# A change to a kernel

A Trainium2 kernel in raw Bass. Each change is traced through the code before it is run; then its result is given, and at the end why.

## The inputs

The reference program's inputs, by name, type and shape:

~~~text
x: float32 [2048, 256]
adj: float32 [2048, 2048]
L0_gnn_W1: float32 [256, 256]
L0_gnn_b1: float32 [256]
L0_gnn_W3: float32 [256, 256]
L0_gnn_b3: float32 [256]
L0_gnn_Wf: float32 [256, 256]
L0_gnn_bf: float32 [256]
L0_ffn_gate_w: float32 [256, 8]
L0_ffn_W1: float32 [8, 256, 1024]
L0_ffn_W2: float32 [8, 1024, 256]
L0_ffn_W3: float32 [8, 256, 1024]
~~~

## The kernel

This version passes the check below. Parts that the changes do not touch are left out, as marked.

~~~python
import concourse.bass as bass
from concourse import mybir
from concourse.alu_op_type import AluOpType as ALU
from contextlib import ExitStack
F32 = mybir.dt.float32
F32R = mybir.dt.float32r
BF16 = mybir.dt.bfloat16
I32 = mybir.dt.int32
U32 = mybir.dt.uint32
ACT = mybir.ActivationFunctionType
AX = mybir.AxisListType
def gnn_and_routed_ffn(nc, x, adj, W1, b1, W3, b3, Wf, bf, gate_w, EW1, EW2, EW3, out):
    P = nc.NUM_PARTITIONS
    N, D = x.shape
    E, _, H = EW1.shape
    KD = D // P
    KH = H // P
    NT = N // P
    CT = 4
    NC = NT // CT
    CW = CT * P
    TOPK = 2
    TILES = (TOPK * N + E * (P - 1)) // P
    EPS = 1e-5
# ... lines 25 to 33 stand in the diff
            return ctx.enter_context(nc.semaphore(name))
        KB = 1024
        arena = ctx.enter_context(nc.sbuf_tensor("arena", [P, 202 * KB // 4], F32))
        base = 16512
        def at(name, shape, dtype, kb):
            return nc.alloc_sbuf_tensor_at(name, shape, dtype, offset=base + int(kb * KB))
# ... lines 40 to 42 left out
        z2 = at("z2", [P, NT - CT, D], F32, 160)
        W1s = at("W1s", [P, 2, KD, D], F32R, 172)
        aT = at("aT", [P, 2, KD, CW], F32R, 176)
        x_res = at("x_res", [P, CT, D], F32, 160)
# ... lines 47 to 54 stand in the diff
        hT = at("hT", [P, 2, KD, CW], F32, 176)
        hTs = at("hTs", [P, 2, KD, CW], F32R, 176)
        hTf = at("hTf", [P, 2, KD, CW], F32, 176)
# ... lines 58 to 64 stand in the diff
        ew = at("ew", [P, 2 * EWS], F32R, 24)
        xg = at("xg", [P, TILES, D], F32, 120)
        heT = at("heT", [P, 2, KH, P], F32R, 160)
        he = at("he", [P, H], F32, 168)
# ... lines 69 to 72 left out
        def sb(name, shape, dt):
            return ctx.enter_context(nc.sbuf_tensor(name, shape, dt))
        ident = sb("ident", [P, P], F32)
        iota = sb("iota", [P, P], F32)
# ... lines 77 to 83 left out
        pcol = sb("pcol", [P, 1], F32)
        idx = sb("idx", [P, TILES], I32)
        wt = sb("wt", [P, TILES], F32)
        idx_st = sb("idx_st", [P, YR, 1], I32)
        used = [0]
        def cut(*shape):
            n = 1
            for s in shape:
                n *= s
            v = route[:, used[0]:used[0] + n]
            used[0] += n
            if len(shape) == 1:
                return v
            names = " ".join("abcd"[:len(shape)])
            return v.rearrange(f"p ({names}) -> p {names}", **dict(zip("abcd", shape)))
# ... lines 99 to 103 left out
        ix8 = cut(CT, E).bitcast(U32)
        oh = cut(2, CT, E)
        ohpos = cut(2, CT, E)
        idxf = cut(2, CT)
# ... lines 108 to 142 stand in the diff
        sel_p = bank[1][:, 0:TILES]
# ... lines 144 to 155 stand in the diff
        xe_p = bank[7]
        s_const = sem("s_const")
        s_zero = sem("s_zero")
        s_x = [sem(f"s_x_in{g}") for g in range(NC)]
# ... lines 160 to 171 left out
        s_a = sem("s_aT_hi")
# ... lines 173 to 179 left out
        s_lo = sem("s_ring_lo")
        s_adjT = sem("s_adjT")
        s_mm = sem("s_adj_products")
# ... lines 183 to 196 left out
        s_bf = sem("s_bf_parts")
        s_dlt = sem("s_gap")
        s_idxf = sem("s_choices")
# ... lines 200 to 212 stand in the diff
        s_slots = sem("s_slots")
        s_raw = [sem(f"s_raw{i}") for i in range(3)]
        s_ew = sem("s_expert_w")
        s_xg = [sem(f"s_xg{i}") for i in range(YR)]
# ... lines 217 to 225 left out
        s_helo = sem("s_heT_lo")
        s_yp = sem("s_y_psum")
# ... lines 228 to 236 stand in the diff
            return isinstance(v, int)
        def expert_load(sp, e, n):
# ... lines 239 to 241 left out
            sp.dma_start(w_raw[:, n, :].rearrange("p (k d) -> p k d", k=k), one).then_inc(s_raw[n], 16)
        def ew_part(buf, n, lo):
            o = buf * EWS
            if n == 2:
                return ew[:, o + 8 * H + 2 * H * lo:o + 8 * H + 2 * H * (lo + 1)]
            v = ew[:, o + 4 * H * lo:o + 4 * H * (lo + 1)].rearrange("p (k d) -> p k d", k=KD)
            return v[:, :, n * H:(n + 1) * H]
        def raw_part(n):
            raw = w_raw[:, n, :]
            return raw if n == 2 else raw.rearrange("p (k d) -> p k d", k=KD)
# ... lines 252 to 257 stand in the diff
                with engine.If(fill == buf + 1):
                    third(e + 1, buf, n)
        @block.sync
        def _(sp):
            xv = x.rearrange("(t p) d -> p t d", p=P)
            adj_rows = adj.rearrange("(t p) n -> t p n", p=P)
            def x_load(g):
                sp.dma_start(x_in[:, CT * g:CT * (g + 1), :], xv[:, CT * g:CT * (g + 1), :]).then_inc(s_x[g], 16)
            def weight_load(i, w, done):
                sp.dma_start(Wg[:, i, :, :], w.rearrange("(k p) d -> p k d", p=P)).then_inc(done, 16)
            x_load(0)
            weight_load(0, W1, s_w1)
            for t in range(NT):
                if t >= 2:
                    sp.wait_ge(s_adj[t % 2], 16 * (t // 2))
                if CT <= t < CT + NC - 1:
                    x_load(t - CT + 1)
                if t == CT + NC:
# ... lines 276 to 280 left out
                    for i in range(2):
                        sp.dma_start(bf_in[i:i + 1, :], bf.rearrange("(o d) -> o d", o=1)).then_inc(s_w, 16)
                    sp.dma_start(gw[:, :, :], gate_w.rearrange("(k p) e -> p k e", p=P)).then_inc(s_w, 16)
                if t == NT - 2:
                    sp.wait_ge(s_zlo, NT)
                sp.dma_start(adj_s[:, t, :], adj_rows[t, :, :]).then_inc(s_adj[t % 2], 16)
            def residual(c):
                sp.dma_start(x_res[:, :, :], xv[:, CT * c:CT * (c + 1), :]).then_inc(s_xres, 16)
            sp.wait_ge(s_zlo, NT + CT)
# ... lines 290 to 292 left out
            for c in range(NC):
                sp.wait_ge(s_x1, CT * (c + 1))
                sp.dma_start(ov[:, CT * c:CT * (c + 1), :], x1[:, :, :]).then_inc(s_x1st, 16)
                sp.wait_ge(s_xn1, CT * (c + 1))
                sp.dma_start(tv[:, CT * c:CT * (c + 1), :], xn1[:, :, :]).then_inc(s_xn1st, 16)
                if c + 1 < NC:
                    sp.wait_ge(s_xn1st, 16 * (c + 1))
                    sp.wait_ge(s_xtp, CT * (c + 1))
                    residual(c + 1)
                if c == 0:
                    for n in range(3):
                        expert_load(sp, 0, n)
                if c == NC - 2:
# ... lines 306 to 311 stand in the diff
                    expert_load(sp, e, n)
        @block.gpsimd
        def _(pool):
            own = [0]
            def settle(ins):
                own[0] += 1
                ins.then_inc(s_pool, 1)
                pool.wait_ge(s_pool, own[0])
            settle(nc.gpsimd.memset(ident[:, :], 0.0))
            nc.gpsimd.affine_select(out=ident[:, :], in_=ident[:, :], compare_op=ALU.not_equal, fill=1.0, base=0,
                                    pattern=[[-1, P]], channel_multiplier=1).then_inc(s_const, 1)
            nc.gpsimd.memset(zero_rows[:, :], 0.0).then_inc(s_const, 1)
            settle(nc.gpsimd.memset(ones_b[:, :], 1.0))
            settle(nc.gpsimd.affine_select(out=tri[:, :], in_=ones_b[:, :], compare_op=ALU.is_gt, fill=0.0, base=0,
                                           pattern=[[1, P]], channel_multiplier=-1))
            nc.gpsimd.iota(iota[:, :], pattern=[[1, P]], base=0, channel_multiplier=0,
# ... lines 328 to 334 stand in the diff
            settle(nc.gpsimd.affine_select(out=eq_q[:, :], in_=eq_q[:, :], compare_op=ALU.is_ge, fill=0.0, base=0,
                                           pattern=[[-NT, E]], channel_multiplier=1))
            settle(nc.gpsimd.affine_select(out=eq_q[:, :], in_=eq_q[:, :], compare_op=ALU.is_ge, fill=0.0,
                                           base=NT - 1, pattern=[[NT, E]], channel_multiplier=-1)
                   )
            settle(nc.gpsimd.tensor_copy(kq[:, :], pcol[:, :]))
            for e in range(1, E):
                m = nc.gpsimd.tensor_scalar(wt[:, 0:1], pcol[:, :], float(NT * e), float(-NT), ALU.is_ge, ALU.mult)
                settle(m)
                last = nc.gpsimd.tensor_tensor(kq[:, :], kq[:, :], wt[:, 0:1], ALU.add)
# ... lines 345 to 369 stand in the diff
                    out=xg[:, j, :], out_offset=None, in_=table[:, :],
                    in_offset=bass.IndirectOffsetOnAxis(ap=idx[:, j:j + 1], axis=0),
                    bounds_check=N + P - 1).then_inc(s_xg[j % YR], 16)
            def wait_now(which, value):
                pool.wait_ge(which, value)
# ... lines 375 to 395 stand in the diff
        @block.scalar
        def _(act):
# ... lines 398 to 400 left out
            def x_hi(g):
                act.wait_ge(s_xn, g + 1)
                nc.scalar.copy(Z[:, 0, CT * g:CT * (g + 1), :], x_in[:, CT * g:CT * (g + 1), :]).then_inc(s_zhi, CT)
            def hi_of_block(s):
                layer, c, jb = s // S1, s % S1 // NT, s % NT
                blk = adj_s[:, CT * c:CT * (c + 1), jb * P:(jb + 1) * P]
                dst = ring[:, s % RING, 0, :].rearrange("p (i n) -> p i n", i=CT)
                if s >= RING:
                    act.wait_ge(s_mm, s - RING + 1)
                if layer == 0:
                    act.wait_ge(s_tp, s + 1)
                    src = tp[s % 2][:, :].rearrange("p (i n) -> p i n", i=CT)
                    nc.scalar.copy(dst, src).then_inc(s_hi, 1)
                    nc.scalar.copy(blk, src).then_inc(s_adjT, 1)
                else:
                    nc.scalar.copy(dst, blk).then_inc(s_hi, 1)
            def a_hi(c, f):
# ... lines 418 to 423 stand in the diff
                nc.scalar.copy(aT[:, 0, f, :], acc[c % 2][f][:, :]).then_inc(s_a, 1)
            def hidden1(c, f):
                act.wait_ge(s_hp, KD * (c + 1))
                for out_f in (hTs[:, 0, f, :], hTf[:, 1, f, :]):
                    last = nc.scalar.activation(out_f, sm[f][:, :], ACT.Relu, bias=bT[:, 0, f:f + 1])
                last.then_inc(s_h1, 1)
            def hidden2(c):
                act.wait_ge(s_mm, S1 + NT * (c + 1))
# ... lines 432 to 439 left out
            def z_hi(t):
                if t >= NT - CT:
                    act.wait_ge(s_z2p, t + 1)
                    act.wait_ge(s_mm, S1)
                    nc.scalar.copy(Z[:, 0, t, :], sm[t % 2][:, 0:D]).then_inc(s_zhi, 1)
                    return
                act.wait_ge(s_z2, t + 1)
                act.wait_ge(s_mm, S1 - NT + t + 1)
                nc.scalar.copy(Z[:, 0, t, :], z2[:, t, :]).then_inc(s_zhi, 1)
            def token_work(c, k):
# ... lines 450 to 457 left out
                if k in (10, 11):
                    for i in (2 * k - 20, 2 * k - 19):
                        act.wait_ge(s_xtp, CT * c + i + 1)
                        nc.scalar.copy(xT[:, i, :, :],
                                       token_bank(c, i)[:, 0:D].rearrange("p (k n) -> p k n", k=KD)).then_inc(s_xt, 1)
# ... lines 463 to 476 stand in the diff
                layer, c, jb = s // S1, s % S1 // NT, s % NT
                if s == S1:
                    act.wait_ge(s_adjT, S1)
# ... lines 480 to 483 left out
                    x_hi(1 + s // CT)
                if s == CT:
# ... lines 486 to 506 stand in the diff
                token_work(NC - 1, k)
            act.wait_ge(s_exp, NC)
            nc.scalar.activation(dlt[:, :], ex[:, :], ACT.Silu).then_inc(s_alone, 1)
            def xe_hi(j):
# ... lines 511 to 513 left out
                nc.scalar.copy(xeT[:, 0, :, :], xe_p[:, 0:D].rearrange("p (k n) -> p k n", k=KD)).then_inc(s_xehi, 1)
            def y_out(j, u):
                act.wait_ge(s_yp, j + 1)
                if not static(j) or j >= YR:
                    act.wait_ge(s_sc, 16 * (j - YR + 1))
                nc.scalar.copy(idx_st[:, u, :], idx[:, bass.ds(j, 1)])
                nc.scalar.activation(y_st[:, u, :], y_p[:, 0:D], ACT.Copy,
                                     scale=wt[:, bass.ds(j, 1)]).then_inc(s_y, 1)
            def third_hi(e, buf, n):
                act.wait_ge(s_raw[n], 16 * (e + 1))
                nc.scalar.copy(ew_part(buf, n, 0), raw_part(n)).then_inc(s_whi, 1)
            def tile(j, u, plan=None):
# ... lines 526 to 531 stand in the diff
                    nc.scalar.activation(sil[:, h, :], up_p[h][:, :], ACT.Silu).then_inc(s_sil, 1)
                if not (static(j) and j == TILES - 1):
                    xe_hi(j + 1)
                if not (static(j) and j == 0):
# ... lines 536 to 540 left out
            def guarded(j, u):
                with nc.scalar.If(total > j):
                    plan = plan_of(nc.scalar, j)
                    tile(j, u, plan)
                    refill(nc.scalar, plan, 2, third_hi)
                    act.sem_inc(s_alone, 1)
                with nc.scalar.If(total == j):
                    y_out(j - 1, (u - 1) % YR)
# ... lines 549 to 555 stand in the diff
                refill(nc.scalar, plan, 2, third_hi)
            total = nc.scalar.value_load(te_i[0:1, TILES + 1:TILES + 2], min_val=E, max_val=TILES)
            with act.Fori(1, TILES // YR) as i:
# ... lines 559 to 563 left out
        def _(dve):
            own = [0]
            def settle(ins):
                own[0] += 1
                ins.then_inc(s_dve, 1)
                dve.wait_ge(s_dve, own[0])
# ... lines 570 to 573 left out
            def spread():
# ... lines 575 to 577 left out
                nc.vector.tensor_scalar(mv[:, :, 1], mv[:, :, 1], EPS, None, ALU.add).then_inc(s_var, 1)
# ... lines 579 to 581 left out
            def x_norm(g, part):
# ... lines 583 to 594 left out
                if part == 3:
                    dve.wait_ge(s_zhi, CT * (g + 1))
                    tiles = slice(CT * g, CT * (g + 1))
                    nc.vector.tensor_tensor(Z[:, 1, tiles, :], x_in[:, tiles, :], Z[:, 0, tiles, :].bitcast(F32),
                                            ALU.subtract).then_inc(s_zlo, CT)
            def lo_of_block(s):
                layer, c, jb = s // S1, s % S1 // NT, s % NT
# ... lines 602 to 606 left out
                lo = ring[:, s % RING, 1, :].rearrange("p (i n) -> p i n", i=CT)
                src = adj_s[:, CT * c:CT * (c + 1), jb * P:(jb + 1) * P]
                nc.vector.tensor_tensor(lo, src, hi, ALU.subtract).then_inc(s_lo, 1)
            def z_lo(t):
                dve.wait_ge(s_zhi, NT + t + 1)
                src = sm[t % 2][:, 0:D] if t >= NT - CT else z2[:, t, :]
                nc.vector.tensor_tensor(Z[:, 1, t, :], src, Z[:, 0, t, :].bitcast(F32),
                                        ALU.subtract).then_inc(s_zlo, 1)
            def a_lo(c, f):
                dve.wait_ge(s_a, KD * c + f + 1)
                nc.vector.tensor_tensor(aT[:, 1, f, :], acc[c % 2][f][:, :], aT[:, 0, f, :].bitcast(F32),
                                        ALU.subtract).then_inc(s_alo, 1)
            def h_lo(c):
                dve.wait_ge(s_h1, KD * (c + 1))
                nc.vector.tensor_tensor(hTs[:, 1, :, :], hTf[:, 1, :, :], hTs[:, 0, :, :].bitcast(F32),
                                        ALU.subtract).then_inc(s_hlo, 1)
# ... lines 623 to 632 left out
            def tile_counts(n):
                tq = tmp_j[:, 0:2 * E].rearrange("p (a e) -> p a e", a=2)
                if n == 0:
                    dve.wait_ge(s_cnt, 1)
                    mark(nc.vector.tensor_scalar(cnt_i[:, :], cnt_p, float(P - 1), None, ALU.add))
                    mark(nc.vector.memset(end[:, :], 1.0))
                if n == 1:
                    marked()
                    mark(nc.vector.tensor_scalar(cnt_i[:, :], cnt_i[:, :], P.bit_length() - 1, None,
                                                 ALU.logical_shift_right))
                if n == 2:
                    marked()
                    settle(nc.vector.tensor_copy(cnt[:, :], cnt_i[:, :]))
                    mark(nc.vector.tensor_scalar(tl[:, 1, :], cnt[:, :], 1.0, None, ALU.max))
                if n == 3:
                    marked()
                    settle(nc.vector.tensor_tensor_scan(cnt[:, :], end[:, :], tl[:, 1, :], 0.0, ALU.mult, ALU.add))
                    mark(nc.vector.tensor_copy(end[:, :], cnt[:, :]))
                if n == 4:
                    marked()
                    settle(nc.vector.tensor_tensor(tl[:, 0, :], end[:, :], tl[:, 1, :], ALU.subtract))
                    for a in range(2):
                        mark(nc.vector.tensor_tensor(tq[:, a, :], tl[:, a, :], eq_q[:, :], ALU.mult))
                if n == 5:
                    marked()
                    mark(nc.vector.tensor_reduce(sq[:, :], tq, AX.X, ALU.add))
                if n == 6:
                    marked()
                    mark(nc.vector.tensor_scalar(sq[:, 0:1], sq[:, 0:1], kq[:, :], 1.0, ALU.add, ALU.add))
                    mark(nc.vector.tensor_tensor(sq[:, 1:2], kq[:, :], sq[:, 1:2], ALU.is_lt))
# ... lines 663 to 686 stand in the diff
                    dve.wait_ge(s_th, CT * c + i + 1)
                    dve.wait_ge(s_xres, 16 * (c + 1))
                    nc.vector.tensor_tensor(x1[:, i, :], x1[:, i, :], x_res[:, i, :], ALU.add).then_inc(s_x1, 1)
# ... lines 690 to 697 left out
                if k in (8, 9):
                    for i in (2 * k - 16, 2 * k - 15):
                        nc.vector.tensor_scalar(xn1[:, i, :], x1[:, i, :], mv[:, i, 0:1], rstd[:, i:i + 1],
                                                ALU.subtract, ALU.mult).then_inc(s_xn1, 1)
                if k == NT - 2:
# ... lines 703 to 710 left out
                    nc.vector.tensor_tensor(dlt[:, :], m8[:, :, 1], m8[:, :, 0], ALU.subtract).then_inc(s_dlt, 1)
                    nc.vector.tensor_copy(idxf[:, :, :], ix8[:, :, 0:2].rearrange("p i k -> p k i")).then_inc(s_idxf, 1)
# ... lines 713 to 726 left out
                if k == SLOTS[c]:
                    dve.wait_ge(s_pos, c + 1)
                    for k2 in range(2):
                        last = nc.vector.tensor_tensor(ohpos[:, k2, :, :], oh[:, k2, :, :],
                                                       pos_p.rearrange("p (i e) -> p i e", e=E), ALU.mult)
# ... lines 732 to 756 stand in the diff
                nc.vector.tensor_scalar(one_rows[:, :], iota[0:2, :], 0.0, 1.0, ALU.mult, ALU.add)
                nc.vector.tensor_scalar(sign, pcol[0:2, :], -2.0, 1.0, ALU.mult, ALU.add)
                settle(nc.vector.tensor_copy(bf_hi[:, :], bf_in[:, :]))
# ... lines 760 to 765 stand in the diff
                if part == 0:
                    dve.wait_ge(s_w1, 16)
                    settle(nc.vector.tensor_copy(W1s[:, 0, :, :], Wg[:, 0, :, :]))
                    nc.vector.tensor_tensor(W1s[:, 1, :, :], Wg[:, 0, :, :], W1s[:, 0, :, :].bitcast(F32),
                                            ALU.subtract).then_inc(s_w1s, 1)
            x_norm(1, 0)
            for s in range(2 * S1):
                layer, c, jb = s // S1, s % S1 // NT, s % NT
                if s == S1:
                    dve.wait_ge(s_adjT, S1)
# ... lines 776 to 778 left out
                if s == NT - 5:
                    dve.wait_ge(s_const, 4)
                    split_bf()
                if s == NT - 3:
                    settle(nc.vector.tensor_copy(W3s[:, 0, :, :], Wg[:, 1, :, :]))
                    nc.vector.tensor_tensor(W3s[:, 1, :, :], Wg[:, 1, :, :], W3s[:, 0, :, :].bitcast(F32),
# ... lines 785 to 796 stand in the diff
                                z_lo(t)
                if layer == 0 and c == NC - 1 and 2 <= jb < NT - CT + 2:
                    z_lo(jb - 2)
                if layer == 1 and c >= 2:
# ... lines 801 to 818 stand in the diff
            cmp = tmp_j[0:1, 16:16 + TU * (E - 1)].rearrange("p (j e) -> p j e", e=E - 1)
            te, use, fill, wk_t = (tmp_j[0:1, 700 + TU * a:700 + TU * (a + 1)] for a in range(4))
# ... lines 821 to 842 left out
            def row_copy(j, u, i):
# ... lines 844 to 846 left out
                nc.vector.tensor_copy(xs[:, :], xg[:, bass.ds(j, 1), :].rearrange("p o d -> p (o d)")).then_inc(s_xs, 1)
            def xe_lo(j):
                dve.wait_ge(s_xehi, j + 1)
# ... lines 850 to 856 stand in the diff
                if not (static(j) and j == TILES - 1):
# ... lines 858 to 863 stand in the diff
                        dve.wait_ge(s_hep, 2 * j)
                    nc.vector.tensor_tensor(he[:, h * HW:(h + 1) * HW], sil[:, h, :], up_p[2 + h][:, :],
                                            ALU.mult).then_inc(s_he, 1)
                if not (static(j) and j == TILES - 1):
# ... lines 868 to 873 stand in the diff
                                            heT_p[h][:, :].rearrange("p (k n) -> p k n", k=CT),
                                            heT[:, 0, CT * h:CT * (h + 1), :].bitcast(F32),
                                            ALU.subtract).then_inc(s_helo, 1)
            def guarded(j, u, i):
                with nc.vector.If(total > j):
                    plan = plan_of(nc.vector, j)
                    tile(j, u, i, plan)
                    refill(nc.vector, plan, 2, third_lo)
                    dve.sem_inc(s_alone, 1)
            dve.wait_ge(s_te, 1)
# ... lines 884 to 890 stand in the diff
                refill(nc.vector, plan, 2, third_lo)
            total = nc.vector.value_load(te_i[0:1, TILES + 1:TILES + 2], min_val=E, max_val=TILES)
            with dve.Fori(1, TILES // YR - 1) as i:
# ... lines 894 to 898 left out
        def _(pe):
            pe.wait_ge(s_const, 3)
# ... lines 901 to 912 left out
            def product(s):
                n, jb = s // NT, s % NT
                pe.wait_ge(s_lo, s + 1)
# ... lines 916 to 919 left out
                if jb == 0 and n >= 2:
                    if n - 2 < NC:
                        pe.wait_ge(s_alo, KD * (n - 1))
                    else:
                        pe.wait_ge(s_h2, n - 1 - NC)
                    if n >= NC + 2:
                        pe.wait_ge(s_xt, CT * (n - NC - 1))
                hi, lo = ring[:, s % RING, 0, :], ring[:, s % RING, 1, :]
# ... lines 928 to 934 left out
                last.then_inc(s_mm, 1)
# ... lines 936 to 946 left out
            def z2_rows(t):
# ... lines 948 to 954 left out
                for k in range(KD):
                    for hl, wl in ((0, 0), (0, 1), (1, 0)):
                        last = nc.tensor.matmul(sm[t % 2][:, 0:D], hTs[:, hl, k, (t % CT) * P:(t % CT + 1) * P],
# ... lines 958 to 970 stand in the diff
                        b = token_bank(c, i)[:, 0:D]
                        pe.wait_ge(s_h2, c + 1)
# ... lines 973 to 987 left out
                if k in (11, 12):
                    for i in (2 * k - 22, 2 * k - 21):
                        pe.wait_ge(s_xt, CT * c + i + 1)
                        if c >= 1:
                            pe.wait_ge(s_qs, c)
# ... lines 993 to 996 left out
                if k == NT:
# ... lines 998 to 1006 stand in the diff
                layer, c, jb = s // S1, s % S1 // NT, s % NT
# ... lines 1008 to 1021 left out
            for k in range(NT + 1):
                token_work(NC - 2, NT + k)
                token_work(NC - 1, k)
            nc.tensor.matmul(cnt_p, ones_b[:, :], m_bf[:, 2, 0:E], start=True, stop=True).then_inc(s_cnt, 1)
# ... lines 1026 to 1034 stand in the diff
                    pe.wait_ge(s_xelo, j)
                for k in range(KD):
# ... lines 1037 to 1053 left out
            def down_from(buf):
                o = buf * EWS + 8 * H
                three(y_p[:, 0:D], 0, KH, heT, lambda k, lo: ew[:, o + 2 * H * lo + D * k:][:, 0:D]).then_inc(s_yp, 1)
            def up(j, e):
                pe.wait_ge(s_ew, 3 * e + 2)
# ... lines 1059 to 1063 left out
            def down(j, e):
                pe.wait_ge(s_ew, 3 * e + 3)
# ... lines 1066 to 1085 left out
            def middle(j, plan, last=False):
# ... lines 1087 to 1090 left out
                with nc.tensor.If(following[2] == 1):
                    up(j + 1, following[0])
                    if last:
                        pe.wait_ge(s_xelo, TILES)
# ... lines 1095 to 1098 left out
            pe.wait_ge(s_ew, 2)
# ... lines 1100 to 1114 left out
            with nc.tensor.If(plan_of(nc.tensor, TILES)[2] == 2):
                down(TILES - 1, E - 1)
                pe.wait_ge(s_he, 2 * TILES)
# ... lines 1118 to 1134 left out
~~~

## The check

Each version is built for the chip and then run in the instruction-level simulator with its race detector on. The run must end, and the outputs must be finite and agree with the reference within bounds. A version can fail by a data race, a semaphore race, a deadlock, NaN or inf, wrong values, a read of memory that it has not written, or a refusal by the build. The simulator fills memory that was never written with NaN and refuses most reads of bytes that still belong to an earlier tile.

## Change 1, to the kernel above

~~~diff
--- before.py
+++ after.py
@@ -25,9 +25,11 @@
     HW = 512
     RING = 3
     YR = 3
+    AHEAD = 8
     TURN = 6
     assert TILES % YR == 0 and (TILES - 3) % TURN == 0 and NT * E == P and KD == 2
     table = nc.dram_tensor("ffn_in_rows", (N + P, D), F32).ap()
+    slots = nc.dram_tensor("slot_rows", (E * N, 2), F32).ap()
     ctx = ExitStack()
     with ctx:
         def sem(name):
@@ -47,8 +49,6 @@
         x1 = at("x1", [P, CT, D], F32, 164)
         xn1 = x_res
         xT = at("xT", [P, CT, KD, P], F32, 168)
-        oh_q = at("oh_q", [P, 2, P], F32R, 172)
-        oh_s = at("oh_s", [P, 2, 3 * P], F32R, 173)
         zero_rows = at("zero_rows", [P, D], F32, 176)
         bf_in = at("bf_in", [2, D], F32, 177)
         bf_hi = at("bf_hi", [2, D], F32R, 178)
@@ -58,7 +58,6 @@
         ring = at("ring", [P, RING, 2, CW], F32R, 184)
         Wg = at("Wg", [P, 3, KD, D], F32, 196)
         W3s = at("W3s", [P, 2, KD, D], F32R, 196)
-        oh_m = at("oh_m", [P, 2, P], F32, 198)
         route = at("route", [P, KB // 2], F32, 196)
         w_raw = at("w_raw", [P, 3, 2 * H], F32, 0)
         EWS = 12 * H
@@ -108,35 +107,27 @@
         dlt = cut(CT)
         ex = cut(CT)
         wk = cut(2, CT)
-        gsl = cut(2 * CT).bitcast(I32)
-        qi = cut(2 * CT).bitcast(I32)
-        si = cut(2 * CT).bitcast(I32)
-        qf = cut(2 * CT)
-        sf = cut(2 * CT)
+        gsl = cut(NC, 2 * CT).bitcast(I32)
         posk = cut(2, CT)
         cnt = cut(E)
         cnt_i = cut(E).bitcast(I32)
         tl = cut(2, E)
         end = cut(E)
         sq = cut(2)
-        vcol = sb("vcol", [P, NT], F32)
+        val = sb("val", [P, NC, 2 * CT, 2], F32)
         eq_q = sb("eq_q", [P, E], F32)
         kq = sb("kq", [P, 1], F32)
         bf_sign = sb("bf_sign", [2, 1], F32)
         m_bf = sb("m_bf", [P, 3, CT * E], BF16)
-        whi2 = sb("whi2", [P, 2, 2, 2 * CT], F32R)
-        info = at("info", [P, 2, P], F32, 184)
+        info = at("info", [P, P, 2], F32, 184)
         sel = at("sel", [P, P], F32, 185)
         tmp_j = at("tmp_j", [P, 8 * P], F32, 186)
-        oh_q2 = at("oh_q2", [P, 2, P], F32R, 190)
-        oh_s2 = at("oh_s2", [P, 2, 3 * P], F32R, 191)
-        oh_m2 = at("oh_m2", [P, 2, P], F32, 194)
+        no_rows = at("no_rows", [P, P, 2], F32, 179)
         te_i = sb("te_i", [1, TILES + 2], I32)
         bank = [ctx.enter_context(nc.psum_tensor(f"bank{i}", [P, HW], F32)) for i in range(8)]
         acc = [[bank[0], bank[1]], [bank[2], bank[3]]]
         tp = [bank[4], bank[5]]
         sm = [bank[6], bank[7]]
-        info_p = bank[5]
         gate_p = bank[4][:, 0:CT * E]
         pos_p = bank[4][:, CT * E:2 * CT * E]
         cnt_p = bank[0][:, 0:E]
@@ -144,12 +135,6 @@
         wt_p = bank[2][:, 0:TILES]
         def token_bank(c, i):
             return (sm + acc[c % 2])[i]
-        def oh_slot(c, n):
-            m = 2 * CT * c + n
-            four = c >= NC - 2
-            used = m - 1 if not four or (c == NC - 2 and n < 2) else m - 3
-            q, mask, s3 = (oh_q, oh_m, oh_s) if not four or n % 4 < 2 else (oh_q2, oh_m2, oh_s2)
-            return q[:, n % 2, :], mask[:, n % 2, :], s3[:, n % 2, :], used
         up_p = bank[0:4]
         heT_p = bank[4:6]
         y_p = bank[6]
@@ -200,13 +185,13 @@
         s_exp = sem("s_exp")
         s_m = sem("s_chosen")
         s_pos = sem("s_pos_psum")
-        s_oh = sem("s_onehots")
-        s_mask = sem("s_slot_mask")
-        s_ohw = sem("s_weighted_onehots")
-        s_inf = sem("s_info_mm")
+        s_none = sem("s_empty_slots")
+        s_scat = sem("s_slots_stored")
+        s_inf = sem("s_slots_loaded")
         s_qs = sem("s_slot_of_choice")
         s_te = sem("s_tile_experts")
         s_whi = sem("s_expert_w_hi")
+        s_whi0 = sem("s_first_expert_w_hi")
         s_cnt = sem("s_counts_psum")
         s_sel = sem("s_select")
         s_selp = sem("s_slots_psum")
@@ -228,9 +213,7 @@
         s_y = sem("s_y")
         s_sc = sem("s_y_added")
         SLOTS = [NT + (10 if c == NC - 2 else 2) for c in range(NC)]
-        HOT = [[NT + k for k in ((12, 12, 12, 12, 16, 16, 16, 16) if c == NC - 2 else (3, 4, 6, 7, 9, 10, 12, 13))]
-               for c in range(NC)]
-        STEPS = HOT[-1][-1] + 2
+        STEPS = NT + 4
         S1 = NC * NT
         block = ctx.enter_context(nc.Block())
         def static(v):
@@ -252,6 +235,13 @@
         def plan_of(engine, j):
             v = engine.value_load(te_i[0:1, bass.ds(j, 1)], min_val=0, max_val=12 * E * E - 1)
             return v % E, v // E % E, v // (E * E) % 4, v // (4 * E * E)
+        def half_of(v, h):
+            if len(v.shape) == 3:
+                return v[:, h, :]
+            return v[:, h * H:(h + 1) * H]
+        def first_expert_at(c, jb):
+            return {(2, 3): (0, 0), (2, 5): (0, 1), (2, 8): (1, 0), (2, 10): (1, 1),
+                    (3, 3): (2, 0), (3, 5): (2, 1)}.get((c, jb))
         def refill(engine, plan, n, third):
             e, _, _, fill = plan
             for buf in range(2):
@@ -306,6 +296,10 @@
                     for n in range(3):
                         sp.wait_ge(s_ew, n + 1)
                         expert_load(sp, 1, n)
+            sp.wait_ge(s_scat, 16 * 2 * NT)
+            sp.wait_ge(s_lo, 2 * S1)
+            sp.wait_ge(s_mm, 2 * S1)
+            sp.dma_start(info[:, :, :], slots.rearrange("(q s) v -> q s v", s=P)).then_inc(s_inf, 16)
             with sp.Fori(2, E) as e:
                 for n in range(3):
                     sp.wait_ge(s_ew, 3 * (e - 1) + n + 1)
@@ -328,7 +322,10 @@
                            allow_small_or_imprecise_dtypes=True)
             nc.gpsimd.iota(pcol[:, :], pattern=[[0, 1]], base=0, channel_multiplier=1,
                            allow_small_or_imprecise_dtypes=True)
-            nc.gpsimd.iota(vcol[:, :], pattern=[[-P, NT]], base=N, channel_multiplier=-1,
+            nc.gpsimd.iota(val[:, :, :, 0].rearrange("p c (k i) -> p c k i", k=2), pattern=[[CW, NC], [0, 2], [P, CT]],
+                           base=0, channel_multiplier=1, allow_small_or_imprecise_dtypes=True)
+            nc.gpsimd.memset(no_rows[:, :, 1], 0.0)
+            nc.gpsimd.iota(no_rows[:, :, 0], pattern=[[1, P]], base=N, channel_multiplier=0,
                            allow_small_or_imprecise_dtypes=True).then_inc(s_const, 1)
             settle(nc.gpsimd.memset(m_run[:, :, :], 0.0))
             settle(nc.gpsimd.memset(eq_q[:, :], 1.0))
@@ -345,25 +342,18 @@
                 if e < E - 1:
                     settle(last)
             last.then_inc(s_const, 1)
-            def split(e, n):
-                pool.wait_ge(s_raw[n], 16 * (e + 1))
-                nc.gpsimd.tensor_scalar(ew_part(e, n, 0), raw_part(n), 1.0, 0.0, ALU.mult, ALU.add).then_inc(s_whi, 1)
-                pool.wait_ge(s_whi, 3 * e + n + 1)
-                nc.gpsimd.tensor_tensor(ew_part(e, n, 1), raw_part(n), ew_part(e, n, 0).bitcast(F32),
-                                        ALU.subtract).then_inc(s_ew, 1)
-            pool.wait_ge(s_lo, S1 + 2 * NT)
-            split(0, 0)
-            split(0, 1)
-            pool.wait_ge(s_lo, S1 + 3 * NT)
-            split(0, 2)
-            pool.wait_ge(s_lo, 2 * S1)
-            for n in range(3):
-                split(1, n)
+            pool.wait_ge(s_none, 16)
+            for c in range(NC):
+                pool.wait_ge(s_qs, c + 1)
+                for n in range(2 * CT):
+                    nc.gpsimd.indirect_dma_start(
+                        out=slots[:, :], out_offset=bass.IndirectOffsetOnAxis(ap=gsl[:, c, n:n + 1], axis=0),
+                        in_=val[:, c, n, :], in_offset=None, bounds_check=E * N - 1).then_inc(s_scat, 16)
             pool.wait_ge(s_slots, 1)
             pool.wait_ge(s_zero, 32)
             pool.wait_ge(s_xn1st, 16 * NC)
             pool.wait_ge(s_x1st, 16 * NC)
-            for j in range(TILES):
+            def gather(j):
                 if j >= YR:
                     pool.wait_ge(s_xg[j % YR], 16 * (j // YR))
                 nc.gpsimd.indirect_dma_start(
@@ -375,21 +365,24 @@
                 pool.sem_inc(s_alone, 1)
             def add_rows(j, u):
                 wait_now(s_y, j + 1)
-                if not (static(j) and j == 0):
+                if j > 0:
                     wait_now(s_sc, 16 * j)
                 nc.gpsimd.indirect_dma_start(
                     out=out[:, :], out_offset=bass.IndirectOffsetOnAxis(ap=idx_st[:, u, :], axis=0),
                     in_=y_st[:, u, :], in_offset=None, bounds_check=N + P - 1,
                     compute_op=ALU.add).then_inc(s_sc, 16)
-            for u in range(YR):
-                add_rows(u, u)
+            for j in range(AHEAD):
+                gather(j)
             pool.wait_ge(s_te, 1)
             total = nc.gpsimd.value_load(te_i[0:1, TILES + 1:TILES + 2], min_val=E, max_val=TILES)
-            with nc.gpsimd.Fori(1, TILES // YR) as i:
-                for u in range(YR):
-                    j = i * YR + u
+            for j in range(TILES):
+                if j < E:
+                    add_rows(j, j % YR)
+                else:
                     with nc.gpsimd.If(total > j):
-                        add_rows(j, u)
+                        add_rows(j, j % YR)
+                if j + AHEAD < TILES:
+                    gather(j + AHEAD)
             for u in range(YR):
                 pool.wait_ge(s_xg[u], 16 * (TILES // YR))
             pool.wait_ge(s_sc, 16 * total)
@@ -418,6 +411,7 @@
                 act.wait_ge(s_mm, NT * (c + 1))
                 if c == 0:
                     act.wait_ge(s_zero, 32)
+                    act.wait_ge(s_none, 16)
                     act.wait_ge(s_bf, 1)
                 else:
                     act.wait_ge(s_z2p, CT * c)
@@ -463,14 +457,11 @@
                 if k == NT:
                     act.wait_ge(s_dlt, c + 1)
                     nc.scalar.activation(ex[:, :], dlt[:, :], ACT.Exp).then_inc(s_exp, 1)
-                for n in range(2 * CT):
-                    if k == HOT[c][n] + 1:
-                        _, mask, s3, _ = oh_slot(c, n)
-                        act.wait_ge(s_mask, 2 * CT * c + n + 1)
-                        for a in range(2):
-                            last = nc.scalar.activation(s3[:, (a + 1) * P:(a + 2) * P], mask, ACT.Copy,
-                                                        scale=whi2[:, c % 2, a, n:n + 1].bitcast(F32))
-                        last.then_inc(s_ohw, 1)
+            def first_hi(n, h):
+                if h == 0:
+                    act.wait_ge(s_raw[n], 16)
+                    act.wait_ge(s_lo, S1 + (3 if n == 2 else 2) * NT)
+                nc.scalar.copy(half_of(ew_part(0, n, 0), h), half_of(raw_part(n), h)).then_inc(s_whi0, 1)
             roots(1)
             x_hi(0)
             for s in range(2 * S1):
@@ -486,21 +477,26 @@
                     act.wait_ge(s_const, 2)
                     for rows in (table, out):
                         act.dma_start(rows[N:N + P, :], zero_rows[:, :]).then_inc(s_zero, 16)
-                if NT <= s < S1 + NT and jb in (0, 1):
-                    a_hi(s // NT - 1, jb)
-                if NT <= s < S1 + NT and jb in (4, 5):
-                    hidden1(s // NT - 1, jb - 4)
+                    act.wait_ge(s_const, 3)
+                    act.dma_start(slots.rearrange("(q s) v -> q s v", s=P), no_rows[:, :, :]).then_inc(s_none, 16)
+                if NT <= s < S1 + NT and jb == 2:
+                    a_hi(s // NT - 1, 0)
+                    a_hi(s // NT - 1, 1)
+                if NT <= s < S1 + NT and jb in (6, 7):
+                    hidden1(s // NT - 1, jb - 6)
                 if jb == 1 and s > S1 + NT:
                     hidden2(c - 1)
                 if layer == 0 and c == NC - 1 and 2 <= jb < NT - CT + 2:
                     z_hi(jb - 2)
-                if layer == 1 and c == 0 and jb in (8, 9):
-                    z_hi(NT - CT + 2 * jb - 16)
-                    z_hi(NT - CT + 2 * jb - 15)
+                if layer == 1 and c == 0 and jb in (10, 11):
+                    z_hi(NT - CT + 2 * jb - 20)
+                    z_hi(NT - CT + 2 * jb - 19)
                 if layer == 1 and c >= 2:
                     token_work(c - 2, NT + jb)
                 if layer == 1 and c >= 1:
                     token_work(c - 1, jb)
+                if layer == 1 and first_expert_at(c, jb):
+                    first_hi(*first_expert_at(c, jb))
             hidden2(NC - 1)
             for k in range(STEPS):
                 token_work(NC - 2, NT + k)
@@ -526,6 +522,8 @@
                 for h in range(2):
                     if plan:
                         refill(nc.scalar, plan, h, third_hi)
+                    else:
+                        third_hi(1, 1, h)
                     act.wait_ge(s_ab, 2 * j + h + 1)
                     if not (static(j) and j == 0):
                         act.wait_ge(s_he, 2 * j + h - 1)
@@ -549,7 +547,7 @@
             xe_hi(0)
             act.wait_ge(s_te, 1)
             tile(0, 0)
-            act.wait_ge(s_ew, 6)
+            third_hi(1, 1, 2)
             for u in range(1, YR):
                 plan = plan_of(nc.scalar, u)
                 tile(u, u, plan)
@@ -663,24 +661,8 @@
                 if n == 7:
                     marked()
                     settle(nc.vector.tensor_scalar(sq[:, 0:1], sq[:, 0:1], sq[:, 1:2], -1.0, ALU.mult, ALU.add))
-                    settle(nc.vector.tensor_scalar(sel[:, 0:TILES], iota[:, 0:TILES], sq[:, 0:1], None,
-                                                   ALU.is_equal))
-            def one_hot(c, n):
-                m = 2 * CT * c + n
-                t = CT * c + n % CT
-                if n == 0:
-                    dve.wait_ge(s_qs, c + 1)
-                q, mask, s3, mapped = oh_slot(c, n)
-                if c == NC - 2 and n in (2, 3):
-                    dve.wait_ge(s_mm, 2 * S1)
-                elif mapped > 0:
-                    dve.wait_ge(s_inf, mapped)
-                nc.vector.tensor_scalar(q, iota[:, :], qf[:, n:n + 1], None, ALU.is_equal)
-                nc.vector.tensor_scalar(mask, iota[:, :], sf[:, n:n + 1], None, ALU.is_equal).then_inc(s_mask, 1)
-                nc.vector.tensor_scalar(s3[:, 0:P], iota[:, :], sf[:, n:n + 1], vcol[:, t:t + 1],
-                                        ALU.is_equal, ALU.mult).then_inc(s_oh, 1)
-                if c == NC - 1:
-                    tile_counts(n)
+                    nc.vector.tensor_scalar(sel[:, 0:TILES], iota[:, 0:TILES], sq[:, 0:1], None,
+                                            ALU.is_equal).then_inc(s_sel, 1)
             def token_work(c, k):
                 tiles = {4: (0, 1), 5: (2,), 6: (3,)}.get(k, ())
                 for i in tiles:
@@ -732,25 +714,14 @@
                     settle(last)
                     settle(nc.vector.tensor_reduce(posk[:, :, :], ohpos[:, :, :, :], AX.X, ALU.add))
                     dve.wait_ge(s_exp, c + 1)
-                    nc.vector.tensor_scalar(wk[:, 1, :], ex[:, :], 1.0, None, ALU.add)
-                    settle(nc.vector.scalar_tensor_tensor(
-                        out=gsl[:, :], in0=idxf.rearrange("p k i -> p (k i)"), scalar=float(N),
-                        in1=posk.rearrange("p k i -> p (k i)"), op0=ALU.mult, op1=ALU.add))
-                    shift = P.bit_length() - 1
-                    nc.vector.reciprocal(wk[:, 0, :], wk[:, 1, :])
-                    nc.vector.tensor_scalar(qi[:, :], gsl[:, :], shift, None, ALU.logical_shift_right)
-                    settle(nc.vector.tensor_scalar(si[:, :], gsl[:, :], P - 1, None, ALU.bitwise_and))
-                    nc.vector.tensor_tensor(wk[:, 1, :], ex[:, :], wk[:, 0, :], ALU.mult)
-                    nc.vector.tensor_copy(qf[:, :], qi[:, :])
-                    settle(nc.vector.tensor_copy(sf[:, :], si[:, :]))
-                    wkf = wk.rearrange("p k i -> p (k i)")
-                    whi = whi2[:, c % 2, :, :]
-                    settle(nc.vector.tensor_copy(whi[:, 0, :], wkf))
-                    nc.vector.tensor_tensor(whi[:, 1, :], wkf, whi[:, 0, :].bitcast(F32),
-                                            ALU.subtract).then_inc(s_qs, 1)
-                for n in range(2 * CT):
-                    if k == HOT[c][n]:
-                        one_hot(c, n)
+                    settle(nc.vector.tensor_scalar(wk[:, 1, :], ex[:, :], 1.0, None, ALU.add))
+                    nc.vector.scalar_tensor_tensor(
+                        out=gsl[:, c, :], in0=idxf.rearrange("p k i -> p (k i)"), scalar=float(N),
+                        in1=posk.rearrange("p k i -> p (k i)"), op0=ALU.mult, op1=ALU.add)
+                    weight = val[:, c, :, 1].rearrange("p (k i) -> p k i", k=2)
+                    settle(nc.vector.reciprocal(wk[:, 0, :], wk[:, 1, :]))
+                    nc.vector.tensor_copy(weight[:, 0, :], wk[:, 0, :])
+                    nc.vector.tensor_tensor(weight[:, 1, :], ex[:, :], wk[:, 0, :], ALU.mult).then_inc(s_qs, 1)
             def split_bf():
                 dve.wait_ge(s_w, 7 * 16)
                 sign = bf_sign[:, :]
@@ -760,6 +731,12 @@
                 settle(nc.vector.tensor_scalar(bf_hi[:, :], bf_hi[:, :].bitcast(F32), sign, None, ALU.mult))
                 nc.vector.scalar_tensor_tensor(out=bf_parts[:, :], in0=bf_in[:, :], scalar=pcol[0:2, :],
                                                in1=bf_hi[:, :].bitcast(F32), op0=ALU.mult, op1=ALU.add).then_inc(s_bf, 1)
+            def first_lo(n, h):
+                dve.wait_ge(s_whi0, 2 * n + h + 1)
+                lo = nc.vector.tensor_tensor(half_of(ew_part(0, n, 1), h), half_of(raw_part(n), h),
+                                             half_of(ew_part(0, n, 0), h).bitcast(F32), ALU.subtract)
+                if h == 1:
+                    lo.then_inc(s_ew, 1)
             dve.wait_ge(s_const, 3)
             for part in range(4):
                 x_norm(0, part)
@@ -785,12 +762,13 @@
                                             ALU.subtract).then_inc(s_w3s, 1)
                 if NT <= s < S1 + NT:
                     before = s // NT - 1
-                    if jb in (1, 2):
-                        a_lo(before, jb - 1)
-                    if jb == 6:
+                    if jb == 3:
+                        a_lo(before, 0)
+                        a_lo(before, 1)
+                    if jb == 8:
                         h_lo(before)
-                    if jb in (8, 9):
-                        for t in (CT * before + 2 * jb - 16, CT * before + 2 * jb - 15):
+                    if jb in (10, 11):
+                        for t in (CT * before + 2 * jb - 20, CT * before + 2 * jb - 19):
                             if t < NT - CT:
                                 z2_out(t)
                             else:
@@ -801,18 +779,15 @@
                     token_work(c - 2, NT + jb)
                 if layer == 1 and c >= 1:
                     token_work(c - 1, jb)
+                if layer == 1 and first_expert_at(c, jb):
+                    first_lo(*first_expert_at(c, jb))
             for k in range(STEPS):
                 token_work(NC - 2, NT + k)
                 token_work(NC - 1, k)
-            dve.wait_ge(s_inf, 2 * NT)
-            nc.vector.tensor_copy(info[:, 0, :], info_p[:, 0:P]).then_inc(s_sel, 1)
-            settle(nc.vector.tensor_copy(info[:, 1, :], info_p[:, P:2 * P]))
-            nc.vector.tensor_tensor(info[:, 1, :], info[:, 1, :], info_p[:, 2 * P:3 * P], ALU.add).then_inc(s_sel, 1)
+            for n in range(8):
+                tile_counts(n)
             dve.wait_ge(s_selp, 1)
-            pad = tmp_j[:, 640:640 + TILES]
-            settle(nc.vector.tensor_scalar(pad, sel_p, 0.0, pcol[:, :], ALU.is_equal, ALU.mult))
-            nc.vector.scalar_tensor_tensor(out=idx[:, :], in0=pad, scalar=float(N), in1=sel_p,
-                                           op0=ALU.add, op1=ALU.subtract).then_inc(s_slots, 1)
+            nc.vector.tensor_copy(idx[:, :], sel_p).then_inc(s_slots, 1)
             dve.wait_ge(s_selp, 2)
             nc.vector.tensor_copy(wt[:, :], wt_p)
             TU = TILES + 1
@@ -850,7 +825,7 @@
                 nc.vector.tensor_tensor(xeT[:, 1, :, :], xe_p[:, 0:D].rearrange("p (k n) -> p k n", k=KD),
                                         xeT[:, 0, :, :].bitcast(F32), ALU.subtract).then_inc(s_xelo, 1)
             def third_lo(e, buf, n):
-                dve.wait_ge(s_whi, 3 * e + n + 1)
+                dve.wait_ge(s_whi, 3 * (e - 1) + n + 1)
                 nc.vector.tensor_tensor(ew_part(buf, n, 1), raw_part(n), ew_part(buf, n, 0).bitcast(F32),
                                         ALU.subtract).then_inc(s_ew, 1)
             def tile(j, u, i, plan=None):
@@ -858,6 +833,8 @@
                     row_copy(j + 1, (u + 1) % YR, i + (u + 1) // YR)
                 if plan:
                     refill(nc.vector, plan, 0, third_lo)
+                else:
+                    third_lo(1, 1, 0)
                 for h in range(2):
                     dve.wait_ge(s_sil, 2 * j + h + 1)
                     if not (static(j) and j == 0):
@@ -868,6 +845,8 @@
                     xe_lo(j + 1)
                 if plan:
                     refill(nc.vector, plan, 1, third_lo)
+                else:
+                    third_lo(1, 1, 1)
                 for h in range(2):
                     dve.wait_ge(s_hehi, 2 * j + h + 1)
                     nc.vector.tensor_tensor(heT[:, 1, CT * h:CT * (h + 1), :],
@@ -884,7 +863,7 @@
             row_copy(0, 0, 0)
             xe_lo(0)
             tile(0, 0, 0)
-            dve.wait_ge(s_ew, 6)
+            third_lo(1, 1, 2)
             for u in range(1, YR):
                 plan = plan_of(nc.vector, u)
                 tile(u, u, 0, plan)
@@ -958,13 +937,6 @@
                                                 W3s[:, wl, k, :], start=(k == hl == wl == 0),
                                                 stop=(k == KD - 1 and hl == 1))
                 last.then_inc(s_z2p, 1)
-            def slot_map(c, n):
-                m = 2 * CT * c + n
-                pe.wait_ge(s_oh, m + 1)
-                pe.wait_ge(s_ohw, m + 1)
-                q, _, s3, _ = oh_slot(c, n)
-                nc.tensor.matmul(info_p[:, 0:3 * P], q, s3, start=(m == 0),
-                                 stop=(m == 2 * NT - 1)).then_inc(s_inf, 1)
             def token_work(c, k):
                 if k in (2, 3):
                     for i in (2 * k - 4, 2 * k - 3):
@@ -998,9 +970,6 @@
                     pe.wait_ge(s_m, c + 1)
                     nc.tensor.matmul(pos_p, tri[:, :], m_bf[:, 0, :], start=True, stop=False)
                     nc.tensor.matmul(pos_p, ones_b[:, :], m_bf[:, 1, :], start=False, stop=True).then_inc(s_pos, 1)
-                for n in range(2 * CT):
-                    if k == HOT[c][n] + 1:
-                        slot_map(c, n)
             transpose_block(0)
             transpose_block(1)
             for s in range(2 * S1):
@@ -1026,9 +995,10 @@
             for k in range(NT + 1, STEPS):
                 token_work(NC - 2, NT + k)
                 token_work(NC - 1, k)
+            pe.wait_ge(s_sel, 1)
+            pe.wait_ge(s_inf, 16)
             for a, b in enumerate((sel_p, wt_p)):
-                pe.wait_ge(s_sel, a + 1)
-                nc.tensor.matmul(b, info[:, a, :], sel[:, 0:TILES], start=True, stop=True).then_inc(s_selp, 1)
+                nc.tensor.matmul(b, info[:, :, a], sel[:, 0:TILES], start=True, stop=True).then_inc(s_selp, 1)
             def rows_T(j):
                 pe.wait_ge(s_xs, j + 1)
                 if not (static(j) and j == 0):
~~~

### Trace

1. The hunks in order.
- Constants: `AHEAD = 8`, and DRAM `slots` (E*N, 2).
- SBUF placements: `oh_q`, `oh_s`, `oh_m` and their twins go. `info` becomes [P,P,2] at 184, and `no_rows` [P,P,2] is new at 179.
- Route cuts and `sb` tensors: `gsl` becomes (NC, 2*CT); `qi/si/qf/sf`, `vcol` and `whi2` go; `val` arrives.
- PSUM and semaphores: `info_p` goes. `s_oh/s_mask/s_ohw` give way to `s_none/s_scat/s_whi0`. `STEPS` is NT+4.
- SP: an `info` load before the expert loop.
- Pool: two `iota`s and a `memset`, 32 scatters instead of `split`, gathers interleaved with `add_rows`.
- ACT: the `slots` initialisation DMA, `first_hi`, `a_hi` at jb 2, `hidden1` at 6 and 7, `z_hi` at 10 and 11, `third_hi(1, 1, n)` around tile 0.
- DVE: `one_hot` goes, weights go into `val`, `first_lo` is new, `a_lo/h_lo/z2_out` move, `tile_counts` runs in a row, `idx` is a plain copy, `third_lo` has a new count.
- PE: `slot_map` goes, and strided `info[:, :, a]` is the stationary operand.

2. Sizes. KD=2 gives D=256. NT*E=128 with NT=16, E=8 gives N=2048, NC=4, TILES=(4096+1016)//128=39, and both assertions hold. This trace takes H=1024. `info` is 128*2*4=1024 bytes, 184 to 185, and `sel` starts at 185. `tmp_j` is 186 to 190. `no_rows` is 179 to 180, inside `aT` (176 to 184). Route loses 40 floats and gains 32. `val` is 256 bytes against 64+128 removed, a small growth.

3. `no_rows`. Could `aT` overwrite it before the DMA has read it? Pool writes column 1, then column 0 with the third `s_const` increment, and its queue is FIFO. ACT waits `s_const, 3`, issues the DMA, and `a_hi(0, 0)` has `act.wait_ge(s_none, 16)` ahead of its write. `a_lo` waits for `s_a`. The `bf_in` and `bf_hi` rows end at 179. The place of `bf_parts` is left out. Closed on the printed lines.

4. `s_const` still gives 1, 2, 3, 4, because the third moved from `vcol` to `no_rows`. `val` column 0 is written before that third increment, and its value is 512c+128i+p, the token row for `(t p)`. Scatter index n = k*CT+i matches the `[0, 2], [P, CT]` pattern and `idxf`'s "p (k i)". It closes.

5. Slot numbers and weights. `gsl[:, c, :]` = expert*2048+position, at most 16383 = `bounds_check`. The weights are 1/(1+ex) and ex/(1+ex). `wk[:, 1, :]` is settled before the reciprocal, which is settled before both readers. `s_qs` sits on the last DVE operation, after `gsl` and the copy in a FIFO queue. Could `ex` be overwritten too soon? ACT's next Exp waits for `s_dlt`, incremented by DVE after the previous chunk's slot work: for chunk 2 at k=10 of the tail, for chunk 3 later. Closed.

6. Scatters. 4*8=32 DMAs give `s_scat` 512, and SP waits `16 * 2 * NT` = 512, the whole total, so no partial count is trusted. Initialisation precedes them by `pool.wait_ge(s_none, 16)`. The scatters are not ordered among themselves. Do two hit one row? Each (expert, position) is held by one choice, so the rows are disjoint. The Trainium skill's DMA page demands unique indices within one DMA and waits where the same bytes are met; neither rule is broken. A detector that charges the whole tensor would object; nothing printed shows one.

7. `info` load. It overwrites ring slot 0. SP waits `s_lo, 2 * S1` and `s_mm, 2 * S1`, so ring writers and PE readers are done. `sel` and `tmp_j` lost the `s_mm` wait of `one_hot`. Is anything left to order them? `tile_counts(0)` waits `s_cnt`, raised by a PE matmul issued after every product. The skill's TensorE page states that matmuls complete in program order. The wait is therefore covered.

8. Mapping. Row q=e*16+r holds slots of tile r of expert e. `sel[q, j]` is one where j is that tile, so out[s, j] = info[q, s, a]. An empty slot keeps N+s with weight 0, at most 2175 = N+P-1. A tile past `total` has no q: idx 0, weight 0. It is gathered in bounds but never added, because `If(total > j)` guards it. All values are small integers in fp32. The stationary operand steps 2 elements along the free dimension, which is legal. PE waits `s_sel, 1` and `s_inf, 16` first. The outputs are banks 1 and 2, so DVE reading bank 1 does not meet the bank 2 write.

9. `first_hi` and `first_lo`. Buffer 0 spans 24 to 72 KB: n=0,1 fill 24 to 56 and n=2 fills 56 to 72. `adj_s` chunks are 32 KB. n=0,1 wait for `s_lo` S1+32, freeing 0 to 64; n=2 waits for S1+48, freeing up to 96. DVE writes lo parts after `s_whi0` 2n+h+1, so ACT's earlier reads are done too. The schedule produces (0,0),(0,1),(1,0),(1,1),(2,0),(2,1): counts 1 to 6. The halves cover k=0,1 or the two H columns. `s_ew` reaches 1, 2, 3 on h==1.

10. Can that stall? Raw expert 0 is requested by SP after chunk 0 is normalised and stored, in layer 1 c=1; ACT waits at c=2 jb=3. DVE waits for ACT's same-iteration copy, after its own token work. SP waits `s_ew` 3 in its c==2 step; DVE gives it at (3,5), before chunk 2's `x1`. No cycle is found.

11. Expert 1. ACT gives `s_whi` 1, 2 in tile 0 before each `s_ab` wait, and 3 afterwards. DVE waits 3*(1-1)+n+1 = 1, 2, 3. DVE's first is before its `s_sil` wait; its second is after `xe_lo(1)`, before `s_hehi`. PE's `up(1, 1)` needs `s_ew` 5, which does not depend on tile 0's heT, so it arrives. `down(1, 1)` needs 6, made before tile 1. Expert 2 then waits for 4, 5, 6, consistent with ACT's counter. Buffer 1 (72 to 120 KB) is written after `s_te`, hence after all `adj` reads.

12. Gathers. j=0..7 go first, then gather(j+8) after add(j). Tile j's rows need `s_y` j-7 only, so tile 8 needs y 0. Last trip: gather 38 follows add 30, and the final wait is 16*13. When `total` is short the gathers still run. `j < E` is safe since total is at least E. `add_rows` keeps its `s_sc` 16*j wait.

13. Moved steps. Does a later `a_lo`, `h_lo` or `z2_out` block PE? ACT's block s needs `s_mm` s-2 and `s_tp` s+1, so ACT and DVE can run about two blocks past PE's position. If block s is handled at iteration s, DVE reaches jb 3 with PE held at jb 2, and jb 10 with PE at jb 8. PE's positions are in left-out lines 1008-1021, so this is not fully decided; the printed slack allows a shift of two. `STEPS`=20 exceeds `SLOTS[3]`=18 and covers k=10 for chunk 2.

14. Forecast. No printed line gives a fault. The riskiest new accesses are the mutually unordered scatters into `slots`, closed by distinct rows and by `sp.wait_ge(s_scat, 16 * 2 * NT)`, and then the moved steps against unseen PE positions. The version is expected to pass, with a deadlock or a reported DRAM race as the residual risks.

Verdict before the run: it passes the check (chance of passing: 75 in 100).

### Result

The version passed the check.

## Why change 1 passed

A near version failed with a data race:

~~~text
RaceCondition: Single-core race (core 0)
WRITE(aT_54) without proper synchronization with prior op READ(no_rows_80) that updates s_empty_slots to 16, but this WRITE only waited on s_empty_slots >= 0. The prior op is SDMA packets on HWDGE queue of Activation (qActDynamicHW) engines 0,1,2,3,4,5,6,7,8,9,10,11,12,13,14,15 (#2 on engine 0).
Prior Instruction I-630 : ACT DMACopy wait:S[s_const]>=3 out=[dt.float32@slot_rows_set:[[256, 128], [1, 256]]] in=[dt.float32@no_rows_80_set:[[256, 128], [1, 256]]] queue=qActDynamicHW mode=Copy oob_is_err=True cce_op=AluOpType.bypass single_packet=False ant_dge_precooked=True  update:S[s_empty_slots]+=16
[cut]
~~~

From that version to this one (the hunks that bear on the fault; 6 others are left out):

~~~diff
--- before.py
+++ after.py
@@ -408,4 +412,5 @@
                 if c == 0:
                     act.wait_ge(s_zero, 32)
+                    act.wait_ge(s_none, 16)
                     act.wait_ge(s_bf, 1)
                 else:
~~~

`no_rows` is placed at 179 with 1 KB, inside `aT`, which runs from 176 to 184. The `slots` initialisation DMA reads `no_rows` while layer 0 is running, and ACT's `a_hi(0, 1)` later writes `aT[:, 0, 1, :]`, 178 to 180, over the same bytes.

ACT issues both, but issuing the DMA does not finish its read. The code orders them with `act.wait_ge(s_none, 16)` ahead of the first `nc.scalar.copy(aT[:, 0, f, :], ...)`. DVE's `a_lo` waits for `s_a`, so it follows that copy.

The near version lacks that wait. Its message names the read of `no_rows_80` by I-630, an Activation-queue DMA that raises `s_empty_slots` to 16, against a write of `aT_54` that waited for only 0. The message does not name the writing instruction; by the placement it is `a_hi(0, 1)`, since `a_hi(0, 0)` writes only 176 to 178. Pool's own `pool.wait_ge(s_none, 16)` orders the scatters into `slots`, not the `aT` write.

The Trainium skill's DMA page says that only the full completion increment means that the data has landed; that this overwrite had not waited for that DMA's semaphore comes from the message. The six other differing hunks are not printed, so what they change cannot be checked here. Moving `a_hi` later would by itself order nothing.

On a chip. No chip run of this version is shown, and a pass in the simulator leaves that open.

The trace in hindsight. The forecast was right. Step 3 decided it: it found `no_rows` inside `aT` and closed the overlap with the wait that the near version lacks.

Step 8: "All values are small integers in fp32" is false. Column 1 of `info` holds weights, 1/(1+ex) and ex/(1+ex); only column 0 holds integers.

Step 10: "before chunk 2's x1" is false. At c=3, x1 tiles 0 and 1 come at jb 4 and tile 2 at jb 5, ahead of `first_lo(2, 1)`; only tile 3, at jb 6, follows. No cycle results.

Step 9's "freeing 0 to 64" rests on the left-out placement of `adj_s`, and step 13 on left-out PE positions. The pass settles, for the simulator, step 13's deadlock doubt and step 6's doubt about a whole-tensor race on `slots`.

To carry over. When a new SBUF buffer is placed inside another buffer's range and read by a DMA on an HWDGE queue, check that the first later compute write of those bytes, even on the issuing engine, is ordered behind that DMA's full completion, by its own wait or through a chain of waits.
